# A change to a kernel

A Trainium2 kernel in raw Bass. Each change is traced through the code before it is run; then its result is given, and at the end why.

## The inputs

The reference program's inputs, by name, type and shape:

~~~text
x: float32 [4, 256, 256]
ctx_512: float32 [4, 256, 64]
L0_attn_W_DKV_w: float32 [64, 256]
L0_attn_W_DKV_b: float32 [64]
L0_attn_W_UK_w: float32 [2048, 64]
L0_attn_W_UK_b: float32 [2048]
L0_attn_W_UV_w: float32 [2048, 64]
L0_attn_W_UV_b: float32 [2048]
L0_attn_W_KR_w: float32 [64, 128]
L0_attn_W_KR_b: float32 [64]
L0_attn_W_DQ_w: float32 [192, 256]
L0_attn_W_DQ_b: float32 [192]
L0_attn_W_UQ_w: float32 [2048, 192]
L0_attn_W_UQ_b: float32 [2048]
L0_attn_W_QR_w: float32 [64, 128]
L0_attn_W_QR_b: float32 [64]
L0_attn_W_O_w: float32 [256, 2048]
L0_attn_W_O_b: float32 [256]
L0_xattn_W_k: float32 [64, 64]
L0_xattn_b_k: float32 [64]
L0_xattn_ln_gamma: float32 [256]
L0_xattn_ln_beta: float32 [256]
L0_ffn_w_router: float32 [256]
L0_ffn_wq: float32 [256, 2048]
L0_ffn_bq: float32 [2048]
L0_ffn_wk: float32 [256, 1024]
L0_ffn_bk: float32 [1024]
L0_ffn_wv: float32 [256, 1024]
L0_ffn_bv: float32 [1024]
L0_ffn_wo: float32 [2048, 256]
L0_ffn_w_gate: float32 [256, 1024]
L0_ffn_w_up: float32 [256, 1024]
L0_ffn_w_down: float32 [1024, 256]
L0_ffn_ln1_w: float32 [256]
L0_ffn_ln2_w: float32 [256]
L1_attn_w_qkv: float32 [768, 256]
L1_attn_b_qkv: float32 [768]
L1_attn_w_out: float32 [256, 256]
L1_attn_b_out: float32 [256]
L1_xattn_Wq: float32 [256, 256]
L1_xattn_Wkv_expand: float32 [512, 64]
L1_xattn_Wout: float32 [256, 256]
L1_ffn_gate_weight: float32 [28, 256]
L1_ffn_w_gate: float32 [28, 256, 176]
L1_ffn_w_up: float32 [28, 256, 176]
L1_ffn_w_down: float32 [28, 176, 256]
~~~

## The kernel

This version passes the check below. Parts that the changes do not touch are left out, as marked.

~~~python
import itertools
from collections import namedtuple
from contextlib import ExitStack
import numpy as np
import concourse.bass as bass
from concourse import mybir
F32 = mybir.dt.float32
BF16 = mybir.dt.bfloat16
F32R = mybir.dt.float32r
ALU = mybir.AluOpType
ACT = mybir.ActivationFunctionType
X = mybir.AxisListType.X
NEG = -1.0e30
NCH = 39
# ... lines 15 to 20 stand in the diff
Fill = namedtuple("Fill", "t full free k f")
class Chain:
    def __init__(self, sem):
        self.sem, self.n = sem, 0
    def mark(self, ins):
        ins.then_inc(self.sem, 1)
        self.n += 1
class Plan:
    def __init__(self):
        self.seq, self.fills = [], {}
        self.k, self.f = [0] * 8, [0] * 8
    def add(self, name, *args, banks=(), told=True):
        self.seq.append((name, args))
        mine = []
        for b in banks:
            mine.append((b, self.k[b], self.f[b]))
            self.k[b] += 1
# ... lines 38 to 44 stand in the diff
    p = Plan()
    add = p.add
# ... lines 47 to 68 left out
        for hf in range(2):
# ... lines 70 to 143 left out
    for hf in range(2):
# ... lines 145 to 157 left out
    def l1a_out(b):
        add("ao_t", b, banks=[1])
        yield
# ... lines 161 to 193 stand in the diff
                add("m1", t + 1, (2, 3))
# ... lines 195 to 211 stand in the diff
            yield
# ... lines 213 to 250 left out
    def l1x(bs, extra_):
        heads = [(b, h) for b in bs for h in range(16)]
        asked = []
        def extra():
            if extra_ and next(extra_[0], "end") == "end":
                extra_.pop(0)
        def ask():
            for b in bs:
                if b not in asked and b in x3:
                    asked.append(b)
                    extra_.append(x_pre(b))
        for i in range(len(heads) + 5):
            if i < len(heads):
                b = heads[i][0]
                while b not in preq:
                    ask()
                    extra()
                    yield
            if 2 <= i <= len(heads) + 1:
                b, h = heads[i - 2]
                add("xt", 16 * b + h, banks=[x_bank(b)[2]])
            if i >= 5:
                b, h = heads[i - 5]
                add("xpv", 16 * b + h, banks=[x_bank(b)[3]])
                if h == 15:
                    if b + 2 < 4:
                        extra_.append(x_kv(b + 2))
                    extra_.append(x_end(b))
                    extra_.append(router(b))
            if i < len(heads):
                b, h = heads[i]
                add("xs", 16 * b + h, banks=[x_bank(b)[(16 * b + h) % 2]])
                if i % 16 >= 4:
                    ask()
            yield
            if extra_:
                extra()
                yield
    def moe(hf):
        n0 = hf * NCH
        for c in range(NCH + LAG):
            if c < NCH:
                n = n0 + c
                if n + 1 < 2 * NCH:
# ... lines 295 to 301 stand in the diff
                if n == n0:
                    add("y0", hf, banks=[2, 3], told=False)
                add("dn", n)
                if n == n0 + NCH - 1:
                    add("out", hf)
            yield
    def drive(main, side, ratio):
        due = 0.0
        for _ in main:
            due += ratio
            while side is not None and due >= 1.0:
                due -= 1.0
                if next(side, "end") == "end":
                    side = None
        return side
    side = None
# ... lines 318 to 324 stand in the diff
        next(side)
# ... lines 326 to 343 stand in the diff
    return p
def program(nc, D):
    ctx = ExitStack()
    with ctx:
        P = plan()
        sems = {}
        def sem(name):
            if name not in sems:
                sems[name] = ctx.enter_context(nc.semaphore(name))
            return sems[name]
        def sb(name, shape, dt=F32):
            return ctx.enter_context(nc.sbuf_tensor(name, shape, dt))
        B = [ctx.enter_context(nc.psum_tensor(f"B{i}", [128, 512], F32)) for i in range(8)]
        full = [sem(f"bank{i}_full") for i in range(8)]
        free = [sem(f"bank{i}_free") for i in range(8)]
        def fills(name, *args):
            return [Fill(B[b], full[b], free[b], k, f) for b, k, f in P.fills[(name, *args)]]
        def fill(name, *args):
            return fills(name, *args)[0]
        x = sb("x", [128, 8, 256])
        xh = sb("xh", [128, 8, 256])
# ... lines 365 to 372 stand in the diff
        zb = sb("zb", [1, 512], BF16)
        st = sb("st", [128, 8, 6])
        mv = sb("mv", [128, 8, 2])
        rs = sb("rs", [128, 8])
        r1_base = (nc.sbuf_base + 31) // 32 * 32
        R1 = sb("R1", [128, 9248])
        r2_base = (nc.sbuf_base + 31) // 32 * 32
        R2 = sb("R2", [128, 13120])
        def view(R, off, *shape, parts=128):
            n = int(np.prod(shape))
            v = R[0:parts, off:off + n]
            if len(shape) == 2:
                v = v.rearrange("p (a b) -> p a b", b=shape[1])
            elif len(shape) == 3:
                v = v.rearrange("p (a b c) -> p a b c", b=shape[1], c=shape[2])
            return v
        class Carve:
            def __init__(self, R, size, at=0):
                self.R, self.size, self.at = R, size, at
            def __call__(self, *shape, parts=128):
                v = view(self.R, self.at, *shape, parts=parts)
                self.at += int(np.prod(shape))
                assert self.at <= self.size, self.at
                return v
        c1 = Carve(R1, 9248)
        wuq, wuk, wuv, wot = c1(16, 193), c1(16, 65), c1(16, 64), c1(16, 256)
# ... lines 399 to 411 stand in the diff
        bqkv = sb("bqkv", [128, 4096])
        fwo_base = (nc.sbuf_base + 31) // 32 * 32
        fwo = sb("fwo", [128, 16, 256])
        fgu_base = (nc.sbuf_base + 31) // 32 * 32
# ... lines 416 to 422 stand in the diff
        w1q = fg[:, 0:1536].rearrange("p (a b) -> p a b", a=2)
        b1q = fg[:, 1536:2304]
        w1o = fg[:, 2304:2816].rearrange("p (a b) -> p a b", a=2)
        b1o = fg[:, 2816:3072]
        xq = sb("xq", [128, 2, 4, 128])
        xk = sb("xk", [64, 4, 128])
# ... lines 429 to 435 stand in the diff
        cq0, cq1 = c2(1024), c2(1024, parts=65)
# ... lines 437 to 453 left out
        sx = c3(8, 6)
# ... lines 455 to 461 stand in the diff
            r = []
            for k in "hl":
                r.append(nc.alloc_sbuf_tensor_at(name + k, [128, *shape], F32R, offset=at))
# ... lines 465 to 485 left out
        PTf = rp[:, 0:16, :]
# ... lines 487 to 493 stand in the diff
        Sel = qkT[:, 0:8, :]
# ... lines 495 to 502 stand in the diff
        tmp = Pf.rearrange("p a b -> p (a b)")
        r1_at = r1_base
        def over_r1(name, *shape):
            nonlocal r1_at
            t = nc.alloc_sbuf_tensor_at(name, [128, *shape], F32R, offset=r1_at)
            r1_at += 4 * int(np.prod(shape))
            assert r1_at <= r1_base + 4 * 9248
# ... lines 510 to 517 stand in the diff
        ul_ = [over_r1(f"ul{i}", 512) for i in range(2)]
        dh_ = [over_r1(f"dh{i}", 256) for i in range(4)]
# ... lines 520 to 526 stand in the diff
        Sx = [sT(256) for _ in range(2)]
# ... lines 528 to 543 left out
        r30 = [c2(30) for _ in range(2)]
# ... lines 545 to 552 stand in the diff
        def pv4(buf, i, order):
            v = buf[:, i * 1024:(i + 1) * 1024]
            if order == "hgd":
                return v.rearrange("p (h g d) -> p h g d", g=16, d=16)
            return v.rearrange("p (g h d) -> p g h d", h=16, d=16)
        block = ctx.enter_context(nc.Block())
        @block.sync
        def _(e):
            def load(group, out, name):
                e.dma_start(out, D[name]).then_inc(sem("d_" + group), 16)
            load("i", ident[:, :], "ident")
            for b in range(4):
                e.dma_start(x[:, 2 * b:2 * b + 2, :], D["x"][:, 2 * b:2 * b + 2, :]).then_inc(sem(f"d_x{b}"), 16)
            load("s", wuq, "wuq")
            load("s", wuk, "wuk")
# ... lines 568 to 581 stand in the diff
            def ld_wqkv():
# ... lines 583 to 597 left out
            def ld_l1():
                u = fills("gu", 1)[1]
                e.wait_ge(u.full, u.f + 1)
                for name, dst in (("w1q", w1q), ("b1q", b1q), ("w1o", w1o), ("b1o", b1o), ("xv", xv), ("xo", xo)):
                    load("m", dst, name)
# ... lines 603 to 609 stand in the diff
                if half == 0:
                    return
                b, c = divmod(t, 2)
# ... lines 613 to 616 left out
                if c == 1:
                    src = D["scr"][b].rearrange("(q h) (m l) d -> (h m) q (l d)", q=2, l=16)
# ... lines 619 to 621 left out
# ... lines 622 to 627 stand in the diff
                    fetch(n + NR)
            def out(hf):
                for q in range(2):
                    t0 = 4 * hf + 2 * q
                    u = fills("y0", hf)[q]
# ... lines 633 to 639 stand in the diff
            e.wait_ge(sem("d_out"), 64)
        @block.tensor
        def _(e):
            def mm(out, l, r, start, stop):
                return e.matmul(out, l, r, start=start, stop=stop, skip_group_check=True)
# ... lines 645 to 648 left out
            def tr(out, a, idt=None):
                return e.transpose(out, a, ident[:, :] if idt is None else idt)
            def room(u):
                if u.k:
                    e.wait_ge(u.free, u.k)
# ... lines 654 to 662 left out
            def lat_mm(hf, i):
# ... lines 664 to 666 left out
                if i == 0:
                    if hf == 0:
                        e.wait_ge(sem("d_c"), 64)
# ... lines 670 to 723 left out
            def kvT_(hf):
                u = fill("kvT", hf)
# ... lines 726 to 737 stand in the diff
# ... lines 738 to 838 left out
            def pick():
                u0, u1, u2 = fills("pick")
                for c in range(2):
                    a = mm(u0.t[0:4, c * 128:c * 128 + 128], scf[:, 5 * c:5 * c + 34:11], ident[:, :], True, True)
                a.then_inc(u0.full, 1)
                e.wait_ge(sem("mask"), 1)
                for c in range(2):
# ... lines 846 to 853 stand in the diff
                for t in range(8):
                    e.wait_ge(sem("sel"), t + 1)
                    a = mm(u3.t[:, 0:256], Sel[:, t, :], xh[:, t, :], t == 0, t == 7)
# ... lines 857 to 973 left out
            def a_mm(t):
# ... lines 975 to 988 left out
            def sums(t, half):
# ... lines 990 to 1003 stand in the diff
# ... lines 1004 to 1028 left out
            def pair_tr(u, b, name):
                room(u)
                for i in range(2):
# ... lines 1032 to 1038 stand in the diff
            def xp_q(b, g):
# ... lines 1040 to 1108 left out
            def rt_g(b):
# ... lines 1110 to 1115 left out
                        a = mm(u.t[:, s * 32:s * 32 + 28], xT[:, k, t * 128:t * 128 + 128], gt[:, k, :], k == 0, k == 1)
# ... lines 1117 to 1127 stand in the diff
                s = n % 2
                u = fill("up0", n)
                if c == 0:
                    e.wait_ge(sem("xTl"), 2 * hf + 2)
                e.wait_ge(sem("ul"), n + 1)
                room(u)
                for k in range(2):
                    js = slice(2 * k * 128, 2 * k * 128 + 128)
                    a = three(u.t[:, :], (uh_[s][:, js], ul_[s][:, js]), (xTh[hf][:, k, :], xTl[hf][:, k, :]), k == 0, k == 1)
                a.then_inc(u.full, 1)
# ... lines 1138 to 1156 stand in the diff
                    mm(u.t[:, :], zb[0:1, 0:128], zb[0:1, :], True, False)
# ... lines 1158 to 1180 left out
        def _(e):
# ... lines 1182 to 1192 left out
            def ln_stat(tiles):
                for t in tiles:
# ... lines 1195 to 1204 stand in the diff
# ... lines 1205 to 1208 left out
            def lat_mm(hf, i):
                u = fill("lat_mm", hf, i)
                cs_ = slice(hf * 512, hf * 512 + 512)
                if i == 0:
                    e.wait_ge(sem("cks_hi"), hf + 1)
                    e.scalar_tensor_tensor(out=cks[1][:, cs_], in0=u.t[:, :], scalar=cols[:, 0:1], in1=cks[0][:, cs_],
                                           op0=ALU.add, op1=ALU.subtract).then_inc(u.free, 1)
# ... lines 1216 to 1221 left out
            def lat_ckn(hf):
# ... lines 1223 to 1229 stand in the diff
                n = (128, 65)[c]
                src = u.t[0:n, 0:260].rearrange("p (h c) -> p h c", h=4)
                dst = [m[0:n, 2 * g:2 * g + 2, :].rearrange("p a (h c) -> p (a h) c", h=2) for m in (M0, M1)[c]]
                e.wait_ge(sem("M_hi"), 2 * g + c + 1)
                e.tensor_tensor(dst[1], src[:, :, 0:64], dst[0], ALU.subtract).then_inc(u.free, 1)
            def Uw(p):
                u = fill("U", p)
                e.wait_ge(sem("U_hi"), p + 1)
                e.tensor_tensor(U[1][:, p, :], u.t[:, 0:256], U[0][:, p, :], ALU.subtract).then_inc(u.free, 1)
# ... lines 1239 to 1346 left out
            def x0_sc(b):
                for ic in range(2):
# ... lines 1349 to 1352 left out
                    elif ic == 0:
# ... lines 1354 to 1360 stand in the diff
            def rest(k):
                e.drain().then_inc(sem("rest"), 1)
                e.wait_ge(sem("rest"), 4 * (k + 1))
# ... lines 1364 to 1380 stand in the diff
                e.wait_ge(u2.full, u2.f + 1)
                for b in range(4):
                    a = e.scalar_tensor_tensor(out=cT[:, :, b], in0=u2.t[:, b:8:4], scalar=float(32 * b), in1=mT[:, :, b],
                                               op0=ALU.add, op1=ALU.mult)
                    if b < 3:
                        own.mark(a)
# ... lines 1387 to 1393 stand in the diff
                e.wait_ge(u3.full, u3.f + 1)
                e.tensor_copy(xs, u3.t[:, 0:256]).then_inc(u3.free, 1)
            def rms(k):
                u = fill(f"rms{k}")
                src, col, ln_col = ((xs, 3, 3), (xs1, 4, 5))[k - 1]
                e.wait_ge(sem("sq"), k)
# ... lines 1400 to 1402 left out
                e.tensor_scalar(xn, src, sm[:, col:col + 1], None, ALU.mult).then_inc(sem("xn"), 1)
# ... lines 1404 to 1408 left out
            def rms1():
# ... lines 1410 to 1412 left out
                e.tensor_reduce(sm[:, 0:1], u5.t[:, 0:4], X, ALU.add).then_inc(u5.free, 1)
# ... lines 1414 to 1422 left out
            def rot(i, h0):
# ... lines 1424 to 1427 left out
                src = qkv[:, h0 * 128:(h0 + 4) * 128].rearrange("p (h d) -> p h d", d=128)
# ... lines 1429 to 1508 left out
                    e.wait_ge(sem("m2g"), 2 * t - 2)
                    e.wait_ge(sem("m2v"), 2 * t - 2)
# ... lines 1511 to 1523 left out
            def r1(t, i):
                if i % 2:
                    e.wait_ge(own.sem, at_["m1", t, i])
# ... lines 1527 to 1529 left out
                e.tensor_reduce(Sv, pv4(pr, i, "hgd"), X, ALU.add).then_inc(sem("r1"), 1)
            def sm1(t):
                s = t % 2
                Sv = Sx[s].rearrange("p (h g) -> p h g", g=16)
                e.wait_ge(sem("r1"), 4 * t + 4)
                own.mark(e.tensor_reduce(ms[s], Sv, X, ALU.max))
                again()
                e.tensor_tensor(Sv, Sv, ms[s].rearrange("p (h o) -> p h o", o=1).to_broadcast([128, 16, 16]),
                                ALU.subtract).then_inc(sem("a_s"), 1)
            def sm2(t):
# ... lines 1540 to 1546 left out
                e.tensor_tensor(Sv, Sv, ms[s].rearrange("p (h o) -> p h o", o=1).to_broadcast([128, 16, 16]),
                                ALU.mult).then_inc(sem("a_p"), 1)
            def m2(t, i, j):
# ... lines 1550 to 1558 stand in the diff
                e.wait_ge(u.full, u.f + 1)
# ... lines 1560 to 1564 left out
            def xp_stat(b):
# ... lines 1566 to 1572 stand in the diff
                e.wait_ge(u.full, u.f + 1)
# ... lines 1574 to 1579 left out
                e.tensor_scalar(mxx[m][:, 2:4], mxx[m][:, 0:2], -SX, None, ALU.mult).then_inc(sem("x_nm"), 1)
# ... lines 1581 to 1593 left out
            def xe_t(b, qc):
                u = fill("xe_t", b, qc)
                src = u.t[:, :].rearrange("p (h d) -> p h d", d=32)
# ... lines 1597 to 1602 left out
                e.tensor_tensor(Ox[:, qc, :].rearrange("p (h d) -> p h d", d=16), src[:, :, 0:16],
                                rcx[:, qc, :].rearrange("p (h o) -> p h o", o=1).to_broadcast([128, 16, 16]),
                                ALU.mult).then_inc(u.free, 1)
# ... lines 1606 to 1610 left out
            def rt_stat(b):
                u = fill("xe_m", b)
# ... lines 1613 to 1619 stand in the diff
                for s in range(2):
                    e.tensor_reduce(rr[s][:, 0:1], u.t[:, s * 32:s * 32 + 28], X, ALU.max, negate=True).then_inc(sem("rt_m"), 1)
            def rt_k(b):
                u = fill("rt_g", b)
                got = [None, None]
                def step(s, ins):
                    own.mark(ins)
                    got[s] = own.n
                def after(s):
                    e.wait_ge(own.sem, got[s])
# ... lines 1630 to 1648 left out
                for s in range(2):
                    after(s)
                    step(s, e.tensor_scalar(rr[s][:, 3:4], rr[s][:, 3:4], 1e-20, None, ALU.add))
                for s in range(2):
# ... lines 1653 to 1680 stand in the diff
                    e.wait_ge(sem("th"), n + 1)
# ... lines 1682 to 1688 stand in the diff
                if n < NCH:
                    a = e.scalar_tensor_tensor(out=th, in0=th, scalar=0.5, in1=u.t[:, :], op0=ALU.mult, op1=ALU.mult)
# ... lines 1691 to 1699 stand in the diff
                for q in range(2):
                    t0 = 4 * hf + 2 * q
# ... lines 1702 to 1716 left out
        def _(e):
            own = Chain(sem("act"))
            def copy(out, a):
# ... lines 1720 to 1729 stand in the diff
# ... lines 1730 to 1732 left out
            def lat_mm(hf, i):
# ... lines 1734 to 1736 left out
                src, col = u.t[0:rows, :], cols[0:rows, i:i + 1]
                e.wait_ge(u.full, u.f + 1)
                if i == 0:
                    e.activation(cks[0][:, cs_], src, ACT.Identity, bias=col).then_inc(sem("cks_hi"), 1)
                else:
                    e.activation((cq0, cq1)[i - 1][0:rows, cs_], src, ACT.Identity, bias=col).then_inc(u.free, 1)
            def M(g, c):
                u = fill("M", g, c)
                n = (128, 65)[c]
                src = u.t[0:n, 0:260].rearrange("p (h c) -> p h c", h=4)
# ... lines 1747 to 1749 left out
                copy(dst, src[:, :, 0:64]).then_inc(sem("M_hi"), 1)
# ... lines 1751 to 1806 left out
            def x0_exp(b):
                for ic in range(2):
                    t = 2 * b + ic
                    e.wait_ge(sem("x0_max"), t + 1)
                    e.activation(eX[ic], z[ic], ACT.Exp, bias=rx[:, t, 2:3], scale=1.0,
                                 accum_out=rx[:, t, 3:4]).then_inc(sem("x0_exp"), 1)
# ... lines 1813 to 1815 left out
            def gather():
                u4 = fills("gather")[1]
                e.wait_ge(u4.full, u4.f + 1)
                copy(cs[:, 0:128], u4.t[:, 0:128]).then_inc(u4.free, 1)
# ... lines 1820 to 1826 stand in the diff
                e.wait_ge(u5.free, u5.k + 1)
                e.activation(sm[:, 1:2], sm[:, 0:1], ACT.Tanh, scale=0.5).then_inc(sem("gate_t"), 1)
# ... lines 1829 to 1837 left out
            def fS(g):
# ... lines 1839 to 1844 left out
                for hh in range(4):
                    h = 4 * g + hh
                    a = e.activation(Pf[:, h, :], sv[:, hh, :], ACT.Exp, bias=mxf[:, 1, h:h + 1], scale=SF,
                                     accum_out=mxf[:, 2, h:h + 1])
# ... lines 1849 to 1872 left out
                    e.wait_ge(sem("sums"), 4 * t + 4)
# ... lines 1874 to 1939 left out
            def rt_tr(b):
                hf, c0 = divmod(b, 2)
                u = fill("rt_tr", b)
                src = u.t[:, :].rearrange("p (c n) -> p c n", c=2)
                e.wait_ge(u.full, u.f + 1)
                copy(xT[:, :, b * 256:b * 256 + 256], src).then_inc(sem("rt_x"), 1)
                copy(xTh[hf][:, :, c0 * 256:c0 * 256 + 256], src).then_inc(u.free, 1)
                e.wait_ge(u.free, u.k + 1)
                e.sem_inc(sem("rt_x"), 1)
            def rt_g(b):
# ... lines 1950 to 1953 left out
                for s in range(2):
                    a = e.activation(p30[s][:, 0:28], u.t[:, s * 32:s * 32 + 28], ACT.Exp, bias=rr[s][:, 0:1], scale=1.0,
                                     accum_out=rr[s][:, 1:2])
                a.then_inc(u.free, 1)
            def split(n):
# ... lines 1959 to 1967 stand in the diff
# ... lines 1968 to 1972 left out
            def up0(n):
                u, th = fill("up0", n), thb[n % 2]
# ... lines 1975 to 1977 left out
                if n < NCH:
                    e.activation(th, u.t[:, :], ACT.Tanh, scale=0.5).then_inc(sem("th"), 1)
# ... lines 1980 to 1987 stand in the diff
# ... lines 1988 to 1997 left out
        def _(e):
# ... lines 1999 to 2062 left out
            def l1_init():
# ... lines 2064 to 2074 left out
            def m1(t, ii):
# ... lines 2076 to 2081 left out
                if t:
                    e.wait_ge(sem("r1"), 4 * t - 1 + i // 2)
                e.tensor_tensor(pv4(pr, i, "hgd"), q3[:, 4 * i:4 * i + 4].to_broadcast(SH), k3, ALU.mult).then_inc(sem("m1g"), 1)
            def m2(t, i, j):
# ... lines 2086 to 2094 stand in the diff
                e.wait_ge(sem("rt_x"), 2 * b + 2)
                e.tensor_tensor(xTl[hf][:, :, hs], xT[:, :, b * 256:b * 256 + 256], xTh[hf][:, :, hs],
                                ALU.subtract).then_inc(sem("xTl"), 1)
            def split(n):
                s, r, d = n % 2, ring[n % NR], n % 4
                e.wait_ge(sem("uh"), n + 1)
                e.tensor_tensor(ul_[s][:, :], r[:, 0:512], uh_[s][:, :], ALU.subtract).then_inc(sem("ul"), 1)
                e.wait_ge(sem("dh"), n + 1)
                e.tensor_tensor(dl_[d][:, :], r[:, 512:768], dh_[d][:, :], ALU.subtract).then_inc(sem("dl"), 1)
            def up1(n):
                m = n % 3
                e.wait_ge(sem("hh"), n + 1)
                e.tensor_tensor(hl_[m][:, :], thb[n % 2], hh_[m][:, :], ALU.subtract).then_inc(sem("hl"), 1)
# ... lines 2108 to 2117 left out
def lay(inp):
# ... lines 2119 to 2151 left out
    bf = mybir.dt.np(BF16)
# ... lines 2153 to 2171 left out
    d["xq"] = pad(i["L1_xattn_Wq"].T).reshape(2, 128, 4, 128).transpose(1, 0, 2, 3)
    d["xk"] = pad(i["L1_xattn_Wkv_expand"][0:256].T)
# ... lines 2174 to 2183 stand in the diff
        full = np.zeros((NCH * 128, 2, 128), f)
        full[0:4928] = a
        full = full.reshape(NCH, 128, 2, 128).transpose(0, 3, 2, 1)
        w.reshape(NCH, 128, 6, 128)[:, :, u, :] = full[:, :, 0]
        w.reshape(NCH, 128, 6, 128)[:, :, 2 + u, :] = full[:, :, 1]
    w[0:4928, 512:768] = i["L1_ffn_w_down"].reshape(4928, 256)
    d["wmo"] = w.reshape(NCH, 128, 768)
# ... lines 2191 to 2196 stand in the diff
    from concourse.bass_utils import run_bass_kernel_spmd as _run
    nc = _bacc.Bacc("TRN2", target_bir_lowering=False, num_devices=1)
    arrays, D = {}, {}
    for name, a in lay(inputs).items():
        arrays[f"in_{name}"] = a
        D[name] = nc.dram_tensor(f"in_{name}", a.shape, mybir.dt.from_np(a.dtype), kind="ExternalInput").ap()
# ... lines 2203 to 2207 left out
~~~

## The check

Each version is built for the chip and then run in the instruction-level simulator with its race detector on. The run must end, and the outputs must be finite and agree with the reference within bounds. A version can fail by a data race, a semaphore race, a deadlock, NaN or inf, wrong values, a read of memory that it has not written, or a refusal by the build. The simulator fills memory that was never written with NaN and refuses most reads of bytes that still belong to an earlier tile.

## Change 1, to the kernel above

~~~diff
--- before.py
+++ after.py
@@ -15,6 +15,7 @@
 NP = 32
 NR = 2
 LAG = 2
+RATIO = 1.45
 SA = float(128) ** -0.5
 SF = float(128) ** -0.5
 SX = 0.25
@@ -38,7 +39,11 @@
             self.f[b] += told
         self.fills[(name, *args)] = mine
 def x_bank(b):
-    return (2, 3, 4, 5, 6) if b < 3 else (0, 0, 1, 7, 1)
+    return (2, 3, 4, 5, 6) if b < 2 else (6, 7, 0, 1, 1)
+def segments(c):
+    r0, r1 = c * 128, min(c * 128 + 128, 28 * 176)
+    cuts = [r0] + [r for r in range(0, r1, 176) if r > r0] + [r1]
+    return [(a - r0, z - r0, a // 176) for a, z in zip(cuts, cuts[1:])]
 def late_bank(b):
     return 6 if b < 2 else 1
 def plan():
@@ -161,33 +166,33 @@
         add("ao_m", b, banks=[1])
         x3.add(b)
         yield
-    def l1a():
-        add("a_mm", 0, banks=[1, 7])
-        add("a_add", 0)
-        yield
-        add("m1", 0, (0, 1))
-        add("m1", 0, (2, 3))
-        yield
-        for t in range(8):
-            nx = t + 1 < 8
+    def l1a(t0, t1):
+        add("a_mm", t0, banks=[1, 7])
+        add("a_add", t0)
+        yield
+        add("m1", t0, (0, 1))
+        add("m1", t0, (2, 3))
+        yield
+        for t in range(t0, t1):
+            nx = t + 1 < t1
             add("r1", t, 1)
             if nx:
                 add("a_mm", t + 1, banks=[1, 7])
             yield
             add("r1", t, 3)
-            if t:
-                add("sum", t - 1, 0, banks=[0], told=False)
+            if t > t0:
+                add("m2", t - 1, 3, 2)
             yield
-            if nx:
-                add("a_add", t + 1)
             add("r1", t, 0)
+            if t > t0:
+                add("sum", t - 1, 1)
             yield
             add("r1", t, 2)
             yield
             add("sm1", t)
+            if nx:
+                add("a_add", t + 1)
             yield
-            if t:
-                add("sum", t - 1, 1)
             if nx:
                 add("m1", t + 1, (0, 1))
                 yield
@@ -195,17 +200,17 @@
                 yield
             add("sm2", t)
             yield
-            for i, j in ((1, 0), (3, 2)):
-                add("m2", t, i, j)
-                yield
-            if t % 2 == 0 and t:
+            add("m2", t, 1, 0)
+            add("sum", t, 0, banks=[0], told=False)
+            yield
+            if t % 2 == 0 and t > t0:
                 yield from l1a_out(t // 2 - 1)
-        add("sum", 7, 0, banks=[0], told=False)
-        yield
-        add("sum", 7, 1)
+        add("m2", t1 - 1, 3, 2)
+        yield
+        add("sum", t1 - 1, 1)
         for _ in range(5):
             yield
-        yield from l1a_out(3)
+        yield from l1a_out(t1 // 2 - 1)
     def x_kv(b):
         for g in range(3):
             add("x_kv", b, g, banks=[6])
@@ -295,7 +300,7 @@
                     add("split", n + 1)
                 add("up0", n, banks=[4])
                 yield
-                add("up1", n, banks=[5, 6])
+                add("up1", n, banks=[5])
                 yield
             if c >= LAG:
                 n = n0 + c - LAG
@@ -318,7 +323,7 @@
     for t in range(8):
         add("l1_tr", t, banks=[2 + t % 4])
         if t == 1:
-            side = l1a()
+            side = l1a(0, 4)
             next(side)
     kv = [x_kv(0), x_kv(1)]
     while 0 not in x3:
@@ -326,18 +331,20 @@
         if kv and next(kv[0], "end") == "end":
             kv.pop(0)
     extra_ = []
-    side = drive(l1x((0, 1, 2), extra_), side, 0.95)
+    side = drive(l1x((0, 1), extra_), side, 0.95)
     for _ in side or ():
         pass
     while 1 not in cwc:
         if next(extra_[0], "end") == "end":
             extra_.pop(0)
+    add("cw0")
     add("split", 0)
     def second():
-        yield from l1x((3,), extra_)
+        yield from l1a(4, 8)
+        yield from l1x((2, 3), extra_)
         while extra_:
             yield from extra_.pop(0)
-    side = drive(moe(0), second(), 0.5)
+    side = drive(moe(0), second(), RATIO)
     for _ in side or ():
         pass
     drive(moe(1), None, 0)
@@ -365,8 +372,6 @@
         xT = sb("xT", [128, 2, 1024])
         ctxT = sb("ctxT", [65, 1024])
         ident = sb("ident", [128, 128])
-        utri = sb("utri", [128, 128])
-        iota1 = sb("iota1", [128, 128])
         identb = sb("identb", [128, 128], BF16)
         negm = sb("negm", [128, 4, 128], BF16)
         ones = sb("ones", [128, 128])
@@ -399,13 +404,12 @@
         wqkv = view(R1, 0, 2, 4096)
         buv = sb("buv", [128, 16])[:, :]
         bo = sb("bo", [1, 256])[:, :]
-        wdkv = sb("wdkv", [128, 2, 128])
-        wdq = sb("wdq", [128, 2, 192])
+        r3 = Carve(sb("R3", [128, 2436]), 2436)
+        wdkv, wdq, rope, nT = r3(2, 128), r3(2, 192), r3(2, 128), r3(2, 128)
+        wrb, junk, utri, iota1 = r3(256), r3(256), r3(128), r3(128)
+        cs, bkvb, wk1, wk4 = r3(132), r3(64), r3(64, parts=65), r3(256, parts=4)
         cols = sb("cols", [128, 8])
-        bkvb = sb("bkvb", [128, 64])
-        wk1 = sb("wk1", [65, 64])
         gb = sb("gb", [128, 2, 256])
-        wrb = sb("wrb", [128, 256])
         mh = sb("mh", [128, 1])
         early = sb("early", [128, 1])
         bqkv_base = (nc.sbuf_base + 31) // 32 * 32
@@ -416,7 +420,6 @@
         fgu = sb("fgu", [128, 2, 2048])
         fwd_base = (nc.sbuf_base + 31) // 32 * 32
         fwd = sb("fwd", [128, 8, 256])
-        rope = sb("rope", [128, 2, 128])
         fg = fgu[:, :, :].rearrange("p a b -> p (a b)")
         fwo_ = fwo[:, :, :].rearrange("p a b -> p (a b)")
         fwd_ = fwd[:, :, :].rearrange("p a b -> p (a b)")
@@ -429,7 +432,6 @@
         xv = fg[0:64, 3584:3840]
         xo = fg[:, 3072:3584].rearrange("p (a b) -> p a b", a=2)
         gt = sb("gt", [128, 2, 28])
-        selm = bqkv[0:84, 0:NCH * 64].bitcast(BF16)
         SelT = sb("SelT", [128, 8, 128])
         c2 = Carve(R2, 13120)
         T0, T1 = c2(16), c2(16, parts=65)
@@ -455,7 +457,6 @@
         mvx = c3(8, 2)
         rx = c3(8, 4)
         scz = sb("scz", [128, 8, 5])
-        junk = sb("junk", [128, 256])
         at = bqkv_base
         def parts(name, *shape):
             nonlocal at
@@ -487,7 +488,6 @@
         oT = view(R2, 0, 16, 128)
         hT = Pf[:, 0:8, :]
         r2c = Carve(R1, 9248, 8192)
-        wk4 = sb("wk4", [4, 256])
         m8 = sb("m8", [4, 8])
         mT = sb("mT", [128, 2, 4])
         cT = sb("cT", [128, 2, 4])
@@ -495,8 +495,6 @@
         xs = r2c(256)
         xs1 = r2c(256)
         xn = r2c(256)
-        cs = sb("cs", [128, 132])
-        nT = sb("nT", [128, 2, 128])
         sm = sb("sm", [128, 8])
         mxf = sb("mxf", [128, 3, 16])
         scf = scz[:, :, :].rearrange("p a b -> p (a b)")
@@ -510,8 +508,8 @@
             return t
         xTh = [over_r1("xTh", 2, 512)]
         xTl = [over_r1("xTl", 2, 512)]
-        xTh.append(nc.alloc_sbuf_tensor_at("xTh1", [128, 2, 512], F32R, offset=fwo_base))
-        xTl.append(nc.alloc_sbuf_tensor_at("xTl1", [128, 2, 512], F32R, offset=fwo_base + 4096))
+        xTh.append(nc.alloc_sbuf_tensor_at("xTh1", [128, 2, 512], F32R, offset=bqkv_base))
+        xTl.append(nc.alloc_sbuf_tensor_at("xTl1", [128, 2, 512], F32R, offset=bqkv_base + 4096))
         hh_ = [over_r1(f"hh{i}", 512) for i in range(3)]
         hl_ = [over_r1(f"hl{i}", 512) for i in range(3)]
         uh_ = [over_r1(f"uh{i}", 512) for i in range(2)]
@@ -520,7 +518,7 @@
         dl_ = [over_r1(f"dl{i}", 256) for i in range(4)]
         c2 = Carve(R2, 13120)
         pr = fwo_
-        pr2 = view(R1, 2048, 4096)
+        pr2 = r3.R[:, 0:2048]
         bq = Carve(bqkv, 4096, 2496)
         q1 = [bq(768) for _ in range(2)]
         sT = Carve(SelT[:, :, :].rearrange("p a b -> p (a b)"), 1024)
@@ -545,8 +543,12 @@
         m8b = [c2(8) for _ in range(2)]
         rr = [c2(4) for _ in range(2)]
         cwr = [c2(28) for _ in range(2)]
-        cwp = [sb(f"cwp{i}", [128, 3, 28], BF16) for i in range(2)]
-        cwT = [fg[0:84, 3840:4096].bitcast(BF16), fwo_[0:84, 2048:2304].bitcast(BF16)]
+        cwT = fg[0:28, 3840:4096]
+        cwb = [xh[:, 4 + 2 * i:6 + 2 * i, :].rearrange("p a b -> p (a b)") for i in range(2)]
+        cw_n, cw_all = {}, [0, 0]
+        for n in range(2 * NCH):
+            cw_all[n % 2] += len(segments(n % NCH))
+            cw_n[n] = cw_all[n % 2]
         ring = [c2(768) for _ in range(NR)]
         thb = [gb[:, :, :].rearrange("p a b -> p (a b)"), sb("thb", [128, 512])[:, :]]
         SH = [128, 4, 16, 16]
@@ -568,14 +570,14 @@
             load("s2", wuv, "wuv")
             load("s2", wot, "wot")
             load("k", ctxT[:, :], "ctxT")
-            load("k", wk1[:, :], "wk1")
+            load("k", wk1, "wk1")
             load("k", gb[:, :, :], "gb")
-            load("k", wrb[:, :], "wrb")
-            load("k", utri[:, :], "utri")
-            load("k", iota1[:, :], "iota1")
+            load("k", wrb, "wrb")
+            load("k", utri, "utri")
+            load("k", iota1, "iota1")
             load("kb", identb[:, :], "identb")
             load("kb", negm[:, :, :], "negm")
-            load("f", rope[:, :, :], "rope")
+            load("f", rope, "rope")
             load("l", xq[:, :, :, :], "xq")
             load("l", xk[:, :, :], "xk")
             load("l", gt[:, :, :], "gt")
@@ -603,7 +605,6 @@
             def fetch(n):
                 e.dma_start(ring[n % NR], D["wmo"][n % NCH, :, :]).then_inc(sem(f"ring{n % NR}"), 16)
             def l1_init():
-                load("lb", selm, "selm")
                 for n in range(NR):
                     fetch(n)
             def sums(t, half):
@@ -622,6 +623,27 @@
                     e.wait_ge(sem(f"scrw{t - 1}"), 16)
                     e.wait_ge(sem(f"scrw{t}"), 16)
                     e.dma_start(zin[b % 2], src).then_inc(sem(f"scrr{b}"), 16)
+            def rt_c(b):
+                u = fill("rt_c", b)
+                e.wait_ge(u.free, u.k + 1)
+                e.dma_start(D["cwd"][:, b * 256:b * 256 + 256], cwT).then_inc(sem(f"cwd{b}"), 16)
+            def weights(n):
+                hf, c = divmod(n, NCH)
+                for r0, r1, ex in segments(c):
+                    src = D["cwd"][ex:ex + 1, hf * 512:hf * 512 + 512].to_broadcast([r1 - r0, 512])
+                    e.dma_start(cwb[n % 2][r0:r1, :], src).then_inc(sem(f"cwb{n % 2}"), 16)
+            def cw0():
+                e.wait_ge(sem("cwd0"), 16)
+                e.wait_ge(sem("cwd1"), 16)
+                weights(0)
+                weights(1)
+            def up1(n):
+                if n + 2 < 2 * NCH:
+                    if n + 2 == NCH:
+                        e.wait_ge(sem("cwd2"), 16)
+                        e.wait_ge(sem("cwd3"), 16)
+                    e.wait_ge(sem("hw"), n + 1)
+                    weights(n + 2)
             def split(n):
                 if n + NR < 2 * NCH:
                     e.wait_ge(sem("dl"), n + 1)
@@ -633,7 +655,8 @@
                     e.wait_ge(u.free, u.k + 1)
                     e.dma_start(D["outv"][:, t0:t0 + 2, :], x[:, t0:t0 + 2, :]).then_inc(sem("d_out"), 16)
             mine = {"ld_wqkv": ld_wqkv, "ld_bqkv": ld_bqkv, "ld_fgu": ld_fgu, "rest": rest, "ld_l1": ld_l1,
-                    "l1_init": l1_init, "sum": sums, "split": split, "out": out}
+                    "l1_init": l1_init, "sum": sums, "rt_c": rt_c, "cw0": cw0, "up1": up1, "split": split,
+                    "out": out}
             for name, args in P.seq:
                 if name in mine:
                     mine[name](*args)
@@ -726,12 +749,12 @@
                 if hf == 0:
                     e.wait_ge(sem("d_k"), 96)
                 room(u)
-                mm(u.t[0:64, :], wk1[:, :], ctxT[:, hf * 512:hf * 512 + 512], True, True).then_inc(u.full, 1)
+                mm(u.t[0:64, :], wk1, ctxT[:, hf * 512:hf * 512 + 512], True, True).then_inc(u.full, 1)
             def kvn_():
                 u = fill("kvn")
                 room(u)
                 for t in range(8):
-                    a = mm(u.t[:, t * 64:(t + 1) * 64], ctxT[:, t * 128:(t + 1) * 128], wk1[:, :], True, True)
+                    a = mm(u.t[:, t * 64:(t + 1) * 64], ctxT[:, t * 128:(t + 1) * 128], wk1, True, True)
                 a.then_inc(u.full, 1)
             def QV(k):
                 u, j = fill("QV", k), k + 2
@@ -846,8 +869,8 @@
                     a = tr(u1.t[:, c * 4:c * 4 + 4], wk4[:, c * 128:c * 128 + 128], ident[0:4, 0:4])
                 a.then_inc(u1.full, 1)
                 e.wait_ge(u1.free, u1.k + 1)
-                mm(u2.t[:, 0:4], utri[:, :], mT[:, 0, :], True, True)
-                mm(u2.t[:, 4:8], utri[:, :], mT[:, 1, :], True, False)
+                mm(u2.t[:, 0:4], utri, mT[:, 0, :], True, True)
+                mm(u2.t[:, 4:8], utri, mT[:, 1, :], True, False)
                 mm(u2.t[:, 4:8], ones[:, :], mT[:, 0, :], False, True).then_inc(u2.full, 1)
             def gather():
                 u3, u4, u5, u6, u7 = fills("gather")
@@ -990,14 +1013,14 @@
                 u = fill("sum", t, 0)
                 if half == 0:
                     room(u)
-                for i in ((1, 3), (0, 2))[half]:
+                for i in ((1, 0), (3, 2))[half]:
                     if i % 2:
                         e.wait_ge(sem("m2v"), 2 * t + 1 + i // 2)
                     else:
                         e.wait_ge(sem("m2g"), 2 * t + 1 + i // 2)
                     for g in range(4):
-                        a = mm(u.t[:, 0:256], ident[:, :], pr2[:, i * 1024 + g * 256:i * 1024 + g * 256 + 256],
-                               i == 1 and g == 0, i == 2 and g == 3)
+                        o = i % 2 * 1024 + g * 256
+                        a = mm(u.t[:, 0:256], ident[:, :], pr2[:, o:o + 256], i == 1 and g == 0, i == 2 and g == 3)
                     a.then_inc(sem("sums"), 1)
             def ao_t(b):
                 u = fill("ao_t", b)
@@ -1032,7 +1055,7 @@
                     t = 2 * b + i
                     e.wait_ge(sem(name), t + 1)
                     for c in range(2):
-                        a = tr(u.t[:, (2 * c + i) * 128:(2 * c + i) * 128 + 128], xh[:, t, c * 128:(c + 1) * 128])
+                        a = tr(u.t[:, (2 * c + i) * 128:(2 * c + i) * 128 + 128], xh[:, t % 4, c * 128:(c + 1) * 128])
                 a.then_inc(u.full, 1)
             def xp_tr(b):
                 pair_tr(fill("xp_tr", b), b, "xh_x")
@@ -1117,11 +1140,10 @@
                 a.then_inc(u.full, 1)
             def rt_c(b):
                 u = fill("rt_c", b)
-                pb = u.t[:, :].bitcast(BF16)
                 room(u)
                 for s in range(2):
-                    e.wait_ge(sem("cwp"), 2 * b + s + 1)
-                    a = tr(pb[0:84, s * 128:s * 128 + 128], cwp[s][:, :, :].rearrange("p a b -> p (a b)"), identb[:, :])
+                    e.wait_ge(sem("cwr"), 2 * b + s + 1)
+                    a = tr(u.t[0:28, s * 128:s * 128 + 128], cwr[s])
                 a.then_inc(u.full, 1)
             def up0(n):
                 hf, c = divmod(n, NCH)
@@ -1138,19 +1160,12 @@
             def up1(n):
                 hf, c = divmod(n, NCH)
                 s = n % 2
-                u, v = fills("up1", n)
+                u = fill("up1", n)
                 room(u)
                 for k in range(2):
                     js = slice((2 * k + 1) * 128, (2 * k + 1) * 128 + 128)
                     a = three(u.t[:, :], (uh_[s][:, js], ul_[s][:, js]), (xTh[hf][:, k, :], xTl[hf][:, k, :]), k == 0, k == 1)
                 a.then_inc(u.full, 1)
-                if c == 0:
-                    w = fill("rt_c", 2 * hf + 1)
-                    e.wait_ge(w.free, w.k + 1)
-                    if hf == 0:
-                        e.wait_ge(sem("d_lb"), 16)
-                room(v)
-                mm(v.t[:, :], selm[:, c * 128:c * 128 + 128], cwT[hf], True, True).then_inc(v.full, 1)
             def y0(hf):
                 for u in fills("y0", hf):
                     room(u)
@@ -1195,10 +1210,10 @@
                     stat(t, x[:, t, :], st[:, t, :], mv[:, t, :], rs[:, t:t + 1],
                          lambda v, t=t: e.tensor_scalar(v, mv[:, t, 1:2], 1e-5, None, ALU.add))
                     at_[t] = lns.n
-            def ln_xh(tiles, name):
+            def ln_xh(tiles, name, slots=8):
                 for t in tiles:
                     e.wait_ge(sem("rstd"), at_[t])
-                    e.tensor_scalar(xh[:, t, :], x[:, t, :], mv[:, t, 0:1], rs[:, t:t + 1], ALU.subtract,
+                    e.tensor_scalar(xh[:, t % slots, :], x[:, t, :], mv[:, t, 0:1], rs[:, t:t + 1], ALU.subtract,
                                     ALU.mult).then_inc(sem(name), 1)
             def lat_stat(hf):
                 e.wait_ge(sem(f"d_x{2 * hf}"), 16)
@@ -1223,7 +1238,7 @@
                 u = fill("lat_ckn", hf)
                 e.wait_ge(u.full, u.f + 1)
                 e.tensor_tensor(ckn[:, 4 * hf:4 * hf + 4, 0:64], u.t[:, 0:256].rearrange("p (t c) -> p t c", c=64),
-                                bkvb[:, :].rearrange("p (o c) -> p o c", o=1).to_broadcast([128, 4, 64]),
+                                bkvb.rearrange("p (o c) -> p o c", o=1).to_broadcast([128, 4, 64]),
                                 ALU.add).then_inc(u.free, 1)
             def M(g, c):
                 u = fill("M", g, c)
@@ -1354,7 +1369,7 @@
                         e.wait_ge(own.sem, at_["sc"])
                     else:
                         again()
-                    own.mark(e.tensor_tensor_reduce(junk[:, :], xh[:, t, :], wrb[:, :], 1.0, 0.0, ALU.mult, ALU.add,
+                    own.mark(e.tensor_tensor_reduce(junk, xh[:, t, :], wrb, 1.0, 0.0, ALU.mult, ALU.add,
                                                     scz[:, t, t // 2:t // 2 + 1]))
                     at_["sc"] = own.n
                     e.tensor_tensor(x[:, t, :], x[:, t, :], xh[:, t, :], ALU.add)
@@ -1364,17 +1379,17 @@
             def pick():
                 u0, u1, u2 = fills("pick")
                 e.wait_ge(u0.full, u0.f + 1)
-                a = e.tensor_copy(wk4[:, :], u0.t[0:4, 0:256])
+                a = e.tensor_copy(wk4, u0.t[0:4, 0:256])
                 a.then_inc(u0.free, 1)
                 e.wait_ge(u0.free, u0.k + 1)
                 for r in range(4):
                     if r:
                         again()
-                    own.mark(e.max(m8[:, :], wk4[:, :]))
+                    own.mark(e.max(m8[:, :], wk4))
                     again()
-                    own.mark(e.match_replace(wk4[:, :], m8[:, :], wk4[:, :], -3.0e38))
+                    own.mark(e.match_replace(wk4, m8[:, :], wk4, -3.0e38))
                 again()
-                e.tensor_scalar(wk4[:, :], wk4[:, :], -3.0e38, None, ALU.is_equal).then_inc(sem("mask"), 1)
+                e.tensor_scalar(wk4, wk4, -3.0e38, None, ALU.is_equal).then_inc(sem("mask"), 1)
                 e.wait_ge(u1.full, u1.f + 1)
                 e.tensor_copy(mT[:, :, :], u1.t[:, 0:8].rearrange("p (c b) -> p c b", c=2)).then_inc(u1.free, 1)
                 e.wait_ge(u1.free, u1.k + 1)
@@ -1387,7 +1402,7 @@
                 a.then_inc(u2.free, 1)
                 e.wait_ge(u2.free, u2.k + 1)
                 for t in range(8):
-                    e.tensor_scalar(Sel[:, t, :], iota1[:, :], cT[:, t % 2, t // 2:t // 2 + 1], None,
+                    e.tensor_scalar(Sel[:, t, :], iota1, cT[:, t % 2, t // 2:t // 2 + 1], None,
                                     ALU.is_equal).then_inc(sem("sel"), 1)
             def gather():
                 u3 = fills("gather")[0]
@@ -1550,9 +1565,9 @@
                 Pg = Sx[t % 2].rearrange("p (h g o) -> p g h o", g=16, o=1)[:, 4 * i:4 * i + 4].to_broadcast(SH)
                 vg = q1[t % 2][:, 512 + 64 * i:576 + 64 * i].rearrange("p (g o d) -> p g o d", o=1, d=16).to_broadcast(SH)
                 e.wait_ge(sem("a_p"), t + 1)
-                if t:
-                    e.wait_ge(sem("sums"), 4 * t - 3 + i // 2)
-                e.tensor_tensor(pv4(pr2, i, "ghd"), Pg, vg, ALU.mult).then_inc(sem("m2v"), 1)
+                if t or i == 3:
+                    e.wait_ge(sem("sums"), 4 * t - 1 if i == 1 else 4 * t + 1)
+                e.tensor_tensor(pv4(pr2, 1, "ghd"), Pg, vg, ALU.mult).then_inc(sem("m2v"), 1)
             def ao_m(b):
                 u = fill("ao_m", b)
                 xv_ = x[:, 2 * b:2 * b + 2, :]
@@ -1566,7 +1581,7 @@
                 e.wait_ge(own.sem, at_["x3", b])
                 ln_stat((2 * b, 2 * b + 1))
             def xp_xh(b):
-                ln_xh((2 * b, 2 * b + 1), "xh_x")
+                ln_xh((2 * b, 2 * b + 1), "xh_x", 4)
             def x_s(i):
                 u = fill("xs", i)
                 m = i % 4
@@ -1613,7 +1628,7 @@
                 e.wait_ge(u.free, u.k + 1)
                 ln_stat((2 * b, 2 * b + 1))
             def rt_xh(b):
-                ln_xh((2 * b, 2 * b + 1), "xh_rt")
+                ln_xh((2 * b, 2 * b + 1), "xh_rt", 4)
             def rt_g(b):
                 u = fill("rt_g", b)
                 e.wait_ge(u.full, u.f + 1)
@@ -1653,28 +1668,17 @@
                     after(s)
                     step(s, e.reciprocal(rr[s][:, 3:4], rr[s][:, 3:4]))
                 for s in range(2):
+                    if s == 0 and b:
+                        w = fill("rt_c", b - 1)
+                        e.wait_ge(w.full, w.f + 1)
                     after(s)
-                    step(s, e.tensor_scalar(cwr[s], r30[s][:, 0:28], rr[s][:, 3:4], None, ALU.mult))
-                for k in range(3):
-                    for s in range(2):
-                        if k == 0 and s == 0 and b:
-                            w = fill("rt_c", b - 1)
-                            e.wait_ge(w.full, w.f + 1)
-                        after(s)
-                        a = e.tensor_copy(cwp[s][:, k, :], cwr[s])
-                        if k == 2:
-                            a.then_inc(sem("cwp"), 1)
-                        else:
-                            step(s, a)
-                    if k < 2:
-                        for s in range(2):
-                            after(s)
-                            step(s, e.tensor_tensor(cwr[s], cwr[s], cwp[s][:, k, :], ALU.subtract))
+                    e.tensor_scalar(cwr[s], r30[s][:, 0:28], rr[s][:, 3:4], None, ALU.mult).then_inc(sem("cwr"), 1)
             def rt_c(b):
                 u = fill("rt_c", b)
-                hf, c0 = divmod(b, 2)
-                e.wait_ge(u.full, u.f + 1)
-                e.tensor_copy(cwT[hf][:, c0 * 256:c0 * 256 + 256], u.t[:, :].bitcast(BF16)[0:84, 0:256]).then_inc(u.free, 1)
+                e.wait_ge(u.full, u.f + 1)
+                if b:
+                    e.wait_ge(sem(f"cwd{b - 1}"), 16)
+                e.tensor_copy(cwT, u.t[0:28, 0:256]).then_inc(u.free, 1)
             def up0(n):
                 if n < NCH:
                     u, th = fill("up0", n), thb[n % 2]
@@ -1682,7 +1686,7 @@
                     e.scalar_tensor_tensor(out=th, in0=th, scalar=1.0, in1=u.t[:, :], op0=ALU.add,
                                            op1=ALU.mult).then_inc(u.free, 1)
             def up1(n):
-                u, v = fills("up1", n)
+                u = fill("up1", n)
                 th, g = thb[n % 2], fill("up0", n)
                 e.wait_ge(u.full, u.f + 1)
                 e.wait_ge(g.free, g.k + 1)
@@ -1691,9 +1695,9 @@
                 else:
                     a = e.tensor_tensor(th, u.t[:, :], th, ALU.mult)
                 a.then_inc(u.free, 1)
-                e.wait_ge(v.full, v.f + 1)
+                e.wait_ge(sem(f"cwb{n % 2}"), 16 * cw_n[n])
                 e.wait_ge(u.free, u.k + 1)
-                e.tensor_tensor(th, v.t[:, :], th, ALU.mult).then_inc(v.free, 1)
+                e.tensor_tensor(th, cwb[n % 2], th, ALU.mult).then_inc(sem("hw"), 1)
             def out(hf):
                 us = fills("y0", hf)
                 e.wait_ge(sem("dn"), NCH * (hf + 1))
@@ -1720,10 +1724,10 @@
                 return e.activation(out, a, ACT.Copy)
             e.wait_ge(sem("const"), 1)
             e.activation(early[:, :], mh[:, :], ACT.Exp)
-            e.dma_start(wdkv[:, :, :], D["wdkv"]).then_inc(sem("d_c"), 16)
-            e.dma_start(wdq[:, :, :], D["wdq"]).then_inc(sem("d_c"), 16)
+            e.dma_start(wdkv, D["wdkv"]).then_inc(sem("d_c"), 16)
+            e.dma_start(wdq, D["wdq"]).then_inc(sem("d_c"), 16)
             e.dma_start(cols[:, :], D["cols"]).then_inc(sem("d_c"), 16)
-            e.dma_start(bkvb[:, :], D["bkvb"]).then_inc(sem("d_c"), 16)
+            e.dma_start(bkvb, D["bkvb"]).then_inc(sem("d_c"), 16)
             e.dma_start(buv, D["buv"]).then_inc(sem("d_s2"), 16)
             e.dma_start(bo, D["bo"]).then_inc(sem("d_s2"), 16)
             def lat_tr(t):
@@ -1820,7 +1824,7 @@
             def rms(k):
                 w = (fills("gather")[0], fill("fW"))[k - 1]
                 e.wait_ge(w.free, w.k + 1)
-                e.activation(junk[:, :], (xs, xs1)[k - 1], ACT.Square, accum_out=sm[:, 2 + k:3 + k]).then_inc(sem("sq"), 1)
+                e.activation(junk, (xs, xs1)[k - 1], ACT.Square, accum_out=sm[:, 2 + k:3 + k]).then_inc(sem("sq"), 1)
             def rms1():
                 rms(1)
                 u5 = fills("gather")[2]
@@ -1959,9 +1963,9 @@
                 s, r, d = n % 2, ring[n % NR], n % 4
                 e.wait_ge(sem(f"ring{n % NR}"), 16 * (n // NR + 1))
                 if n >= 2:
-                    w = fills("up1", n - 2)[0]
+                    w = fill("up1", n - 2)
                 else:
-                    w = fill("sum", 7, 0)
+                    w = fill("sum", 3, 0)
                 if n >= 2:
                     e.wait_ge(w.full, w.f + 1)
                 else:
@@ -1980,8 +1984,8 @@
                 else:
                     e.activation(th, u.t[:, :], ACT.Silu).then_inc(u.free, 1)
             def up1(n):
-                v, m = fills("up1", n)[1], n % 3
-                e.wait_ge(v.free, v.k + 1)
+                m = n % 3
+                e.wait_ge(sem("hw"), n + 1)
                 if n >= 3:
                     e.wait_ge(sem("dn"), n - 2)
                 copy(hh_[m][:, :], thb[n % 2]).then_inc(sem("hh"), 1)
@@ -2086,9 +2090,9 @@
                 Pg = Sx[t % 2].rearrange("p (h g o) -> p g h o", g=16, o=1)[:, 4 * j:4 * j + 4].to_broadcast(SH)
                 vg = q1[t % 2][:, 512 + 64 * j:576 + 64 * j].rearrange("p (g o d) -> p g o d", o=1, d=16).to_broadcast(SH)
                 e.wait_ge(sem("a_p"), t + 1)
-                if t:
-                    e.wait_ge(sem("sums"), 4 * t - 1 + j // 2)
-                e.tensor_tensor(pv4(pr2, j, "ghd"), Pg, vg, ALU.mult).then_inc(sem("m2g"), 1)
+                if t or j == 2:
+                    e.wait_ge(sem("sums"), 4 * t if j == 0 else 4 * t + 2)
+                e.tensor_tensor(pv4(pr2, 0, "ghd"), Pg, vg, ALU.mult).then_inc(sem("m2g"), 1)
             def rt_tr(b):
                 hf, c0 = divmod(b, 2)
                 hs = slice(c0 * 256, c0 * 256 + 256)
@@ -2174,10 +2178,6 @@
     d["xv"] = i["L1_xattn_Wkv_expand"][256:512].T
     d["xo"] = kc(i["L1_xattn_Wout"].T)
     d["gt"] = kc(i["L1_ffn_gate_weight"].T)
-    e = np.zeros((3, 28, NCH * 128), f)
-    for k in range(28):
-        e[:, k, k * 176:(k + 1) * 176] = 1.0
-    d["selm"] = e.reshape(84, NCH * 128).astype(bf)
     w = np.zeros((NCH * 128, 768), f)
     for u, nm in enumerate(("L1_ffn_w_gate", "L1_ffn_w_up")):
         a = i[nm].transpose(0, 2, 1).reshape(4928, 2, 128)
@@ -2191,6 +2191,7 @@
     return {k: np.ascontiguousarray(v) for k, v in d.items()}
 def extra(nc, D, o):
     D["scr"] = nc.dram_tensor("scr", (4, 16, 256, 16), F32).ap()
+    D["cwd"] = nc.dram_tensor("cwd", (28, 1024), F32).ap()
     D["outv"] = o.rearrange("b (c p) n -> p (b c) n", p=128)
 def kernel(**inputs):
     import concourse.bacc as _bacc
~~~

### Trace

1. The hunks, in order.
- Plan: `RATIO = 1.45`; `x_bank` gives `(6, 7, 0, 1, 1)` for b≥2; `segments(c)` is new.
- `l1a(t0, t1)` runs twice, with m2, sum and a_add reordered. up1 keeps bank 5 only.
- `l1x((0, 1))` comes first, then `add("cw0")`. `second()` runs `l1a(4, 8)` and `l1x((2, 3))` beside `moe(0)`.
- SBUF: R3 of 2436 words replaces several tensors; `selm` and `cwp` go; xTh1/xTl1 move to `bqkv_base`; `pr2` is R3[0:2048]; `cwT` is in fg; `cwb` is xh tiles 4..7.
- Sync: `rt_c`, `cw0`, `up1` and `weights`, with sems cwd{b}, cwb{0,1} and hw, and DRAM `cwd`.
- PE, Vector, Scalar, GpSimd: the sum order is 1,0,3,2; xh is indexed `t % 4`; rt_c is fp32; up1 multiplies by `cwb`; sem cwr is new.
- Host: `selm` is dropped and `cwd` is declared.

2. R3 size. 256+384+256+256+256+256+128+128+132+64+64+256 = 2436, which meets the assert. The removed tensors come to 9744 bytes and R3 is 4·2436 = 9744 bytes. There is no growth.

3. Does pr2 over R3 hit live data? It covers wdkv, wdq, rope, nT, wrb, junk, utri, iota1 and cs[0:128]. The printed users are the layer 0 phases lat, x0, pick, gather and rms. The last printed junk write is Scalar's rms(2), which raises `sq`, and Vector waits `sq` in rms. GpSimd's first m2 waits `a_p`, raised by Vector much later. Reads by PE (utri, wdkv) precede a_mm on PE, whose result Vector waits for. bkvb, wk1 and wk4 lie past word 2048. This closes for the printed users.

4. pr2 slots. Quarters 1 and 3 share words 1024.., and 0 and 2 share words 0... PE raises `sums` to 4t+1 after i=1, 4t+2 after i=0, 4t+3 after i=3 and 4t+4 after i=2.
- m2v i=1 at t must follow the read of (t-1, 3), at 4t-1: the code has `4 * t - 1 if i == 1`.
- i=3 needs 4t+1, j=0 needs 4t and j=2 needs 4t+2. All match.
- At t=0, `if t or i == 3` still makes the second user of the slot wait for sums≥1. At t=4, i=1 waits for 15.
- The accumulation starts at i=1 g=0 and stops at i=2 g=3, the first and last issued. Scalar's `4 * t + 4` covers the whole group.

5. Can the new l1a order deadlock? Trip t=5 on Vector: r1(5,1), r1(5,3), m2(4,3), r1(5,0), r1(5,2), sm1, a_add(6), m1(6), sm2, m2(5,1). m2(4,3) waits for sums 17, raised by sum(4,0) on PE, which was added in trip 4. The other half of sum(4,0) waits for m2g 9, from m2(4,·,0), which waits for sums 16 from tile 3. GpSimd's m1(6, 0) waits for r1 ≥ 23, the third r1 of tile 5, earlier in the plan. Bank 0 for sum(5,0) is freed by Scalar after sums 20, from sum(4,1), which is also earlier. At the end m2(7,3,2) and sum(7,1) are added before l1a_out(3). Every wait points backwards.

6. q1 and Sx are double buffers. a_add(t) waits `2 * t - 2` on m2g and m2v, meaning tiles up to t-2 are finished. a_add(t+1) is added after m2(t-1, 3, 2), so the Vector count is reachable, and r1(t) follows a_add(t). Closed.

7. moe(0) now runs beside l1a(4,8). over_r1 fills R1 to 2048+1536+1536+1024+1024+2048 = 9216 words; pr2 has left R1. a_mm reads weights w1q in fg. xT columns 512..1023 belong to tiles 4..7, while routers 0 and 1 wrote only 0..511. split(0) and split(1) wait for sum(3,0), which is in the plan before `add("split", 0)`. xTh1/xTl1 take bqkv words 0..2047, and q1 starts at 2496. pr keeps fwo to itself. Where zin and the remaining l1a scratch lie is left out.

8. xh with four slots. xp_xh(2) overwrites tiles 0 and 1, last read by rt_tr(0) on PE. The plan drains until 1 is in cwc, so routers 0 and 1 come earlier, and Vector's rt_g(0) waited for a PE result issued after rt_tr(0). The Trainium skill (TensorE page) states that matmuls complete in program order, so that read is over. cwb's first DMA waits cwd0 and cwd1, behind PE's rt_c, hence behind l1_tr(4) to l1_tr(7), which used tiles 4..7.

9. Gate weights. rt_c transposes cwr [128,28] into u.t[0:28, 128 columns]: fp32 in and out, legal. cwr is rewritten only after rt_c(b-1) is full. cwT is rewritten after `cwd{b-1}` reaches 16. The DMA reading cwT waits for `u.free`. Each cwd sem carries one DMA.

10. weights(n). Chunk 0: r0=0, r1=128, one segment. Chunk 1: 128..256 with a cut at 176, giving rows 0:48 for expert 0 and 48:128 for expert 1. Chunk 38: 4864..4928, rows 0:64 only. Are rows 64..127 unwritten then? Slot 0 was filled on all 128 rows by chunk 36, and the zero padding of wmo makes the product 0 times finite. In the second half n=77 takes slot 1, which n=75 filled. Closed.

11. Several DMAs share cwb{n%2}. The Trainium skill (DMA page) warns that in-flight DMAs sharing a semaphore make an intermediate count meaningless. Vector waits for `16 * cw_n[n]`, the cumulative total of everything issued on that parity, and weights(n+2) is issued only after `hw` reaches n+1, behind that wait. The full total is unambiguous, and the reuse is ordered by hw too.

12. Does sync hang on itself? sync up1(n) waits hw n+1: it needs PE up1(n), ring n (fetched at split(n-2)) and weights n (issued at up1(n-2) or cw0). All are earlier. At n=37, `n + 2 == NCH` makes it wait cwd2 and cwd3. Those DMAs sit in the same sync queue at rt_c(2) and rt_c(3), so both must be added before up1(37), or it hangs.

13. Count. moe(0) yields 3 times per chunk for c<39; up1(37) follows 3·37+1 = 112 yields, giving floor(112·1.45) = 162 side steps. l1a(4,8) needs 2 + (9+9+9+7) + 1 + 5 = 42 plus two l1a_out. l1x((2,3)) has 37 trips, so 79 before extras. About 83 remain for two each of l1a_out, x_pre, x_end and router, roughly 41 per batch. The lengths of x_pre, x_end and router are left out. At 0.5 the former plan gave 59 steps to one batch of 21 trips plus extras, leaving 38, though that drive never required completion. The count looks sufficient but cannot be proved.

14. Banks. moe holds 2, 3, 4 and 5; l1a uses 0, 1 and 7; l1x(2,3) uses 6, 7, 0 and 1. The shared bank 1 for xpv and later fills is ordered by room() and the per-bank count, and the printed consumers run in plan order. The up1 multiply reads cwb and th in SBUF, both starting at partition 0. Scalar's hh copy waits hw n+1, after that multiply.

15. Weighing. No printed line fails. The riskiest new access is the DMA rewrite of cwb, closed by `e.wait_ge(sem("hw"), n + 1)` and the cumulative wait. The remaining risk is a hang at up1(37) if the side work is longer than 162 steps, then an unseen l1a buffer sharing space with moe. The forecast is that it passes.

Verdict before the run: it passes the check (chance of passing: 71 in 100).

### Result

The version passed the check.

## Why change 1 passed

A near version deadlocked:

~~~text
DeadlockException: Deadlock detected!
simulate(): machine quiescent with 13 timeline(s) still parked — deadlock:
  Core 0: ACT waits for an instruction of its own.
  Core 0: ACT is stuck at I-10439 (Activation, kernel.py:1724): bank0_free (Sem108) is 34 and must be >= 38. ACT I-10478 (Activation, kernel.py:1724) would add 1, but comes 25 instructions after this wait, on the same engine; 35 more instructions would add to it.
  Core 0: PE is stuck at I-3353 (EventSemaphore, just before kernel.py:667): ul (Sem180) is 0 and must be >= 1. PL I-11931 (TensorTensor, kernel.py:2105) would add 1, but PL is stuck at it; 77 more instructions would add to it.
[cut]
~~~

From that version to this one:

~~~diff
--- before.py
+++ after.py
@@ -1966,5 +1966,5 @@
                     w = fill("up1", n - 2)
                 else:
-                    w = fill("sum", 7, 0)
+                    w = fill("sum", 3, 0)
                 if n >= 2:
                     e.wait_ge(w.full, w.f + 1)
~~~

Change 1 moves the second half of layer 1's first attention behind the start of the expert loop. `add("split", 0)` now stands before `second()`, which runs `l1a(4, 8)`. Each engine follows plan order, so a wait in Scalar's `split(0)` for an increment that Scalar itself makes must be met by work planned earlier. `w = fill("sum", 3, 0)` keeps this: tile 3 belongs to `l1a(0, 4)`, which is drained before `split(0)`.

The near version kept `fill("sum", 7, 0)`. Its message says ACT needs `bank0_free` >= 38 and has 34. Tiles 4 to 7 make one bank 0 fill each, and those four fills are the gap. The increment ACT I-10478 comes 25 instructions later on the same queue, so ACT waits for itself. Pool's split waits for `uh` from ACT, and PE waits for `ul`, which is 0, with I-11931 and 77 more to come: 78 splits, two passes of `NCH = 39`.

With tile 3 the need is likely 34, by the same count; the `w.free` wait itself is not printed. The deciding rule comes from the code's plan order and the message. The Trainium skill's strict FIFO for ScalarE agrees. The old target was safe in the passing kernel because all eight tiles were planned in one `l1a()`, ahead of `split(0)`.

The trace in hindsight. The forecast was right. Step 7 decided it: "split(0) and split(1) wait for sum(3,0), which is in the plan before `add("split", 0)`", exactly the line the near version lacks. The recounts hold: 2436 words and 9744 bytes, 9216 words in R1, sums 17 and 16, r1 23, 112 yields, 162 side steps, 42 and 37 giving 79, with 83 left. Steps 3, 7 and 14 rested partly on left-out lines, step 8 on an unprinted reader of xh in l1_tr. Step 13 was an estimate because the lengths of the extras are not printed. The pass settles the feared hang at up1(37) and the unseen buffer overlap for the simulator only; a chip run is not run.

To carry over. When a plan moves part of a phase behind a consumer that starts on the same in-order engines, recheck every wait naming that phase's last fill: its increment must come earlier in the queue than the wait.
